# A change to a kernel

A Trainium2 kernel in raw Bass. Each change is traced through the code before it is run; then its result is given, and at the end why.

## The inputs

From the reference program:

~~~python
kernel_name = 'mk_perceiver_d2_seqx_r8_75a08e'
~~~

The reference program's inputs, by name, type and shape:

~~~text
x: float32 [8, 32, 256]
ctx_2048: float32 [8, 512, 256]
mask_BxS2_bk0: bool [8, 512]
L0_xattn_ln_w: float32 [256]
L0_xattn_ln_b: float32 [256]
L0_xattn_wq: float32 [2048, 256]
L0_xattn_wq_scale: float32 []
L0_xattn_q_in_scale: float32 [256]
L0_xattn_wqx: float32 [2048, 256]
L0_xattn_wqx_scale: float32 []
L0_xattn_qx_in_scale: float32 [256]
L0_xattn_wk: float32 [1024, 256]
L0_xattn_wk_scale: float32 []
L0_xattn_k_in_scale: float32 [256]
L0_xattn_wv: float32 [1024, 256]
L0_xattn_wv_scale: float32 []
L0_xattn_v_in_scale: float32 [256]
L0_xattn_w_kv_x: float32 [2048, 256]
L0_xattn_qln_w: float32 [128]
L0_xattn_qln_b: float32 [128]
L0_xattn_kln_w: float32 [128]
L0_xattn_kln_b: float32 [128]
L0_xattn_qxln_w: float32 [128]
L0_xattn_qxln_b: float32 [128]
L0_xattn_kxln_w: float32 [128]
L0_xattn_kxln_b: float32 [128]
L0_xattn_wproj: float32 [256, 4096]
L0_xattn_proj_w_scale: float32 []
L0_xattn_proj_in_scale: float32 []
L0_xattn_proj_smooth: float32 [4096]
L0_attn_Wxproj: float32 [129, 256]
L0_attn_Winproj: float32 [64, 256]
L0_attn_Woutproj: float32 [256, 64]
L0_attn_conv_w: float32 [256, 1, 4]
L0_attn_conv_b: float32 [256]
L0_attn_A_log: float32 [64]
L0_attn_D: float32 [256]
L0_ffn_Wr: float32 [256, 8]
L0_ffn_Wg: float32 [8, 256, 256]
L0_ffn_Wu: float32 [8, 256, 256]
L0_ffn_Wd: float32 [8, 256, 256]
L1_attn_Wq: float32 [256, 256]
L1_attn_Wk: float32 [256, 64]
L1_attn_Wv: float32 [256, 64]
L1_attn_Wo: float32 [256, 256]
L1_ffn_lut: float32 [16]
L1_ffn_gate_idx: int32 [688, 256]
L1_ffn_up_idx: int32 [688, 256]
L1_ffn_down_idx: int32 [256, 688]
~~~

## The kernel

This version passes the check below. Parts that the changes do not touch are left out, as marked.

~~~python
from contextlib import ExitStack
import concourse.bass as bass
from concourse import mybir
fp32 = mybir.dt.float32
fp32r = mybir.dt.float32r
bf16 = mybir.dt.bfloat16
u16 = mybir.dt.uint16
u8 = mybir.dt.uint8
i32 = mybir.dt.int32
ALU = mybir.AluOpType
ACT = mybir.ActivationFunctionType
AX = mybir.AxisListType.X
DS = bass.DynSlice
B, S, C, NK = 8, 32, 256, 512
T = B * S
TT, CT, KT = T // 128, C // 128, NK // 128
G, HPG, D = 8, 2, 128
NH = G * HPG
# ... lines 19 to 38 left out
NVEC = _n
CONST, _n = {}, 0
for _name, _w in [("ident", 128), ("ones", 128), ("center", 128), ("mixed", S), ("cos", S), ("sin", S), ("iota", LUTN)]:
    CONST[_name] = slice(_n, _n + _w)
    _n += _w
NCONST = _n
FRONT, LOOP, LAST, TAIL, LATE = range(5)
WORDS = [
    ("consts", NCONST, FRONT, LATE), ("vec", NVEC, FRONT, LATE), ("small", 936, FRONT, LATE),
    ("x", TT * C, FRONT, LATE), ("A_first", NH * C, FRONT, TAIL),
    ("A_last", NH * C, FRONT, LOOP), ("ctxT_ring", 2 * CT * NK, FRONT, LAST), ("ctx_ring", 2 * KT * C, FRONT, LAST),
    ("wkT", CT * G * D, FRONT, LOOP), ("wvT", CT * G * D, FRONT, LAST), ("wkc", G * C, FRONT, LOOP),
    ("ctx_hi0", CT * NK, FRONT, LOOP), ("beta", NH * T, FRONT, LAST), ("A_hi", CT * NK, FRONT, LAST),
    ("sq", 512, FRONT, LAST), ("qfront", 1024, FRONT, LAST),
    ("gu_a", 2 * 2 * CT * C, LAST, TAIL, "wkT"), ("gu_b", 2 * 2 * CT * C, LAST, TAIL, "wkc"),
    ("ssmw", 4 * CT * SSM + C + CT * NE, LAST, TAIL, "ctx_hi0"), ("down", NE * CT * C, LAST, TAIL, "A_last"),
    ("wch", 2 * CT * 1024, FRONT, FRONT), ("zu", NH * T, FRONT, FRONT), ("catc", NH * T, FRONT, FRONT),
# ... lines 56 to 62 stand in the diff
    ("idx", NLUT // 4, LOOP, LATE), ("low_bit", NLUT // 4, LOOP, LATE),
    ("keysT", CT * B * NK, TAIL, LATE), ("mask", 2 * TT * NK, TAIL, LATE),
    ("h", TT * C, TAIL, LATE), ("hT", CT * T, TAIL, LATE), ("maskraw", TT * NK // 4, TAIL, TAIL),
    ("hpad", CT * B * (S + 3), TAIL, TAIL),
    ("moe", 2 * 2 * CT * T, TAIL, TAIL), ("gu_hi", 2 * 2 * CT * C, TAIL, TAIL),
    ("hT_hi", CT * T, TAIL, TAIL), ("hT_lo", CT * T, TAIL, TAIL),
    ("ffn", 2 * IT * T, LATE, LATE), ("rot", 2 * 512 + 2 * 2 * 128 + 2 * 256 + 2 * C, LATE, LATE),
    ("rotact", 4 * 1024, LATE, LATE), ("probs", 2 * TT * NK, LATE, LATE),
]
def place():
    at, done = {}, []
    for name, words, first, last, *over in WORDS:
        words += -words % 8
        near = sorted((p, p + w) for p, w, a, z in done if a <= last and z >= first)
        spot = at[over[0]] if over else 0
        for p, q in near:
            if p - spot >= words:
# ... lines 80 to 85 left out
for _n in (0, 1):
    RING += [(f"turn{_n}", 4, "act"), (f"beta{_n}", 1, "act"), (f"A{_n}", 8, "act")]
RING += [("turn2", 4, "act"), ("turn3", 4, "act"), ("scores3", 1, "dve"), ("turn4", 4, "act"), ("mix3", 4, "act"),
         ("mix4", 4, "act")]
RING_AT, RING_OWNER = {}, []
for _name, _w, _who in RING:
    RING_AT[_name] = len(RING_OWNER)
    RING_OWNER += [_who] * _w
def reads(who, upto):
    return RING_OWNER[:upto].count(who)
ZORDER = [0, 1, 2, 3, 4]
def build(nc, io, out):
    ctx = ExitStack()
    with ctx:
        at, words = place()
        size = {name: w for name, w, *_ in WORDS}
        size["A"], at["A"] = size["A_first"] + size["A_last"], at["A_first"]
        def tensor(name, dtype):
            with ExitStack() as stack:
                if at[name]:
# ... lines 106 to 112 stand in the diff
        def sem(name):
            return ctx.enter_context(nc.semaphore(name))
        def buf(name, *dims, skip=0, dtype=fp32):
            n = 1
            for d in dims:
                n *= d
            wide = {fp32: 1, fp32r: 1, i32: 1, bf16: 2, u8: 4}[dtype]
            v = tensors[name, dtype if dtype == fp32r else fp32][:, skip:skip + -(-n // wide)]
            if dtype not in (fp32, fp32r):
                v = v.bitcast(dtype)
            if len(dims) == 2:
                return v.rearrange("p (a b) -> p a b", a=dims[0])
            if len(dims) == 3:
                return v.rearrange("p (a b c) -> p a b c", a=dims[0], b=dims[1])
            return v
        def bank(n, *dims):
            v = PS[:, n * 512:(n + 1) * 512]
            if len(dims) == 2:
                return v[:, 0:dims[0] * dims[1]].rearrange("p (a b) -> p a b", a=dims[0])
            if len(dims) == 3:
                return v[:, 0:dims[0] * dims[1] * dims[2]].rearrange("p (a b c) -> p a b c", a=dims[0], b=dims[1])
            return v
# ... lines 135 to 139 left out
        ident, ones = const("ident"), const("ones")
        _at = [0]
        def small(*dims):
# ... lines 143 to 145 left out
            v = buf("small", *dims, skip=_at[0])
# ... lines 147 to 152 left out
        ssq, krs0, krs = small(2, KT, G), small(KT, G), small(2, KT, G)
        kvar, knt, eps = small(KT, G), small(KT, G), small(1)
        mcol, mbeta, mshift, offset = small(4), small(4), small(4), small(B, 4)
# ... lines 156 to 168 left out
        ld_const, ld_x, ld_wkn, ld_wkT, ld_wvT = (sem(n) for n in ("ld_const", "ld_x", "ld_wkn", "ld_wkT", "ld_wvT"))
        ld_chunk = [sem("ld_chunk0"), sem("ld_chunk1")]
        ld_wpc, ld_wpx = sem("ld_wpc"), sem("ld_wpx")
        ld_idx = [sem("ld_idx0"), sem("ld_idx1"), sem("ld_idx2")]
        dve_step, act_step, pool_step = sem("dve_step"), sem("act_step"), sem("pool_step")
        ln_var, ln_rstd, ln_done = sem("ln_var"), sem("ln_rstd"), sem("ln_done")
        low_full, low_read = sem("low_full"), sem("low_read")
        u_ready = sem("u_ready")
        catc_ready = sem("catc_ready")
        wpx_hi_ready, wpx_split = sem("wpx_hi_ready"), sem("wpx_split")
        wk_hi_ready, wk_split = sem("wk_hi_ready"), sem("wk_split")
        ctx_hi_ready, ctx_split, A_hi_ready, A_split = (sem(n) for n in ("ctx_hi_ready", "ctx_split", "A_hi_ready",
                                                                         "A_split"))
        z_act, deviations, y_core = (sem(n) for n in ("z_act", "deviations", "y_core"))
        xs_ready, wk_centered, bk_ready = sem("xs_ready"), sem("wk_centered"), sem("bk_ready")
        proj_full, proj_read = sem("proj_full"), sem("proj_read")
        z_ready = sem("z_ready")
        ring_full = sem("ring_full")
        ring_read = {"act": sem("ring_read_act"), "dve": sem("ring_read_dve")}
        shifted_core, exp_core, weights_core = (sem(n) for n in ("shifted_core", "exp_core", "weights_core"))
        core_full, core_added = sem("core_full"), sem("core_added")
        eps_ready, loop_over = sem("eps_ready"), sem("loop_over")
        ld_ctxT, ld_ctx = [sem("ld_ctxT0"), sem("ld_ctxT1")], [sem("ld_ctx0"), sem("ld_ctx1")]
        kx_full, sq_ready, krstd_ready, krs_ready, beta_turned = (sem(n) for n in ("kx_full", "sq_ready", "krstd_ready",
                                                                                   "krs_ready", "beta_turned"))
        st_full, scaled, sum_read, mxf_ready, tr_full, m_ready, mb_full = (sem(n) for n in (
# ... lines 195 to 200 stand in the diff
        class Steps:
            def __init__(self, eng, s):
                self.eng, self.s, self.base, self.k = eng, s, 0, 0
            def __call__(self, ins):
                ins.then_inc(self.s, 1)
                self.k += 1
                self.eng.wait_ge(self.s, self.base + self.k)
            def loop(self, i, first, per):
                self.start, self.per, self.first = self.base + self.k, per, first
                self.base, self.k = (i - first) * per + self.start, 0
            def over(self, turns):
                assert self.k == self.per, self.k
                self.base, self.k = self.start + turns * self.per, 0
        def newton(dve, step, r, r0, v, t):
            step(nc.vector.tensor_tensor(t, r0, r0, ALU.mult))
            step(nc.vector.scalar_tensor_tensor(t, t, -0.5, v, ALU.mult, ALU.mult))
            step(nc.vector.scalar_tensor_tensor(r, t, 1.5, r0, ALU.add, ALU.mult))
# ... lines 218 to 232 left out
        def token_norm(dve, step, src, dst, k):
            stats(dve, step, TT, [src[:, j, :] for j in range(TT)], k)
            for j in range(TT):
                last = nc.vector.tensor_scalar(dst[:, j, :], src[:, j, :], mv[:, j, 0:1], rs[:, j:j + 1],
                                               ALU.subtract, ALU.mult)
            return last
        y_bf = buf("qfront", 1024, dtype=bf16)
        m_bf = buf("qfront", 1024, skip=512, dtype=bf16)
        catc_flat = [buf("catc", 4 * T, skip=4 * T * n) for n in range(4)]
        y_q, e_q, m_q = (buf("qtmp", 512, skip=256 * i, dtype=bf16) for i in range(3))
        t_q = buf("qtmp", 512, skip=768)
        def round_fp8(step, n, dst):
# ... lines 245 to 248 left out
            return nc.vector.tensor_tensor(dst, dst, m_bf[:, 0:n], ALU.subtract)
        wkn = buf("raw", G * C, skip=2048)
        wkc = buf("wkc", G, C)
        wkT, wvT = buf("wkT", CT, G * D), buf("wvT", CT, G * D)
        wch = [buf("wch", CT, 1024), buf("wch", CT, 1024, skip=2048)]
        wpc = buf("zu", NH, C)
        raw = [buf("raw", TT, 1024), buf("raw", TT, 1024, skip=2048)]
        RAW_SLOT = {0: 0, 1: 1, 2: 0, 3: 1, 4: 0}
        lnT, xs = buf("lnT", CT, T), buf("xs", 4, CT, T)
        zlnT, uT, kT, v = buf("zu", 8, T), buf("zu", 8, T, skip=8 * T), buf("kT", G, T), buf("v", TT, 1024)
        zq = [zlnT, buf("xs", 8, T)]
        at_s = [buf("attn", 16, 32, skip=1024 * n) for n in range(2)]
        at_p = [buf("attn", 16, 32, skip=1024 * n + 512) for n in range(2)]
        y_all = [buf("wch", 8, T, skip=2048 + 1024 * n, dtype=bf16) for n in range(2)]
        bk = wide[:, 0:32]
        catc = buf("catc", NH, T)
        assert at["A_last"] == at["A_first"] + NH * C
        A = buf("A", B, CT, NH * S)
        beta = buf("beta", 4, T)
        ctxT = [buf("ctxT_ring", CT, NK), buf("ctxT_ring", CT, NK, skip=CT * NK)]
        keysr = [buf("ctx_ring", KT, C), buf("ctx_ring", KT, C, skip=KT * C)]
        sS = [buf("s", KT, NK), buf("s", KT, NK, skip=KT * NK)]
# ... lines 271 to 276 stand in the diff
        lutt = buf("luttmp", 3, CT * IPAD)
        low_bit = buf("low_bit", 3, CT * IPAD, dtype=u8)
        idx_raw = buf("luttmp", 3, CT * IPAD, dtype=i32)
        lutw = buf("lutw", 3, CT * IPAD)
        wpx = buf("A_first", NH, C)
        wpx_lo, wpx_hi = buf("A_first", NH, C, dtype=fp32r), buf("beta", NH, C, dtype=fp32r)
        betaT = buf("qfront", 4, T)
        wk_hi, wk_lo = buf("wkc", CT, G * D, dtype=fp32r), buf("wkT", CT, G * D, dtype=fp32r)
        ctx_hi = [buf("ctx_hi0", CT, NK, dtype=fp32r), buf("ctx_hi1", CT, NK, dtype=fp32r)]
        ctx_lo = [buf("ctxT_ring", CT, NK, skip=k * CT * NK, dtype=fp32r) for k in range(2)]
        A_hi = buf("A_hi", CT, NK, dtype=fp32r)
        A_lo = buf("A", B, CT, NH * S, dtype=fp32r)
        SCALE = D ** -0.5
        def score_bank(b, t, *dims):
            return bank((2, 3, 2, 3)[t] if isinstance(b, int) and b == 0 else (2, 3, 7, 2)[t], *dims)
        busy = consts[:, 0:256].bitcast(bf16)
        def keep_clock(n, nb):
            for _ in range(n):
                nc.tensor.matmul(bank(nb), busy[:, 0:128], busy, start=True, stop=True)
        def loop_pe(pe, turn, mix_core, scores_core):
            def step(b, k, pair=None, prev=True, more=True, late_pair=None):
# ... lines 298 to 308 left out
                if late_pair is not None:
# ... lines 310 to 312 left out
                    keys(b + 1, 1 - k, range(2, KT))
                elif more:
                    keys(b + 1, 1 - k)
            def scores(b, k):
                pe.wait_ge(ctx_split, b + 1)
                pe.wait_ge(A_split, b + 1)
                if not (isinstance(b, int) and b < 2):
                    pe.wait_ge(sum_read, b - 1)
                for t in range(KT):
                    if t == 1 and isinstance(b, int) and b == 0:
                        pe.wait_ge(low_read, 1)
                    elif t == 1 and isinstance(b, int) and b == B - 1:
                        pe.wait_ge(v_read, B - 1)
                    elif t == 1 and k == 0:
                        pe.wait_ge(v_read, b - 1)
                    if t == 2 and isinstance(b, int) and b == 1:
                        pe.wait_ge(core_added, 1)
                    if isinstance(b, int) and b == 0:
                        if t > 1:
                            pe.wait_ge(scaled, t - 1)
                    elif t == 3:
                        pe.wait_ge(scaled, 4 * b + 1)
                    lo = A_lo[:, b, :, :] if isinstance(b, int) else A_lo[:, DS(b, 1), :, :].rearrange(
                        "p o c m -> p (o c) m")
                    product(score_bank(b, t), k, t, A_hi, lo).then_inc(st_full, 1)
            def keys(b, k, tiles=range(KT)):
                pe.wait_ge(ctx_split, b + 1)
                for t in tiles:
                    n = 4 * b + t
                    for hf in range(2):
                        if not (isinstance(b, int) and n == 0):
# ... lines 344 to 354 left out
            def maxima(b):
                pe.wait_ge(mxf_ready, b + 1)
                if not (isinstance(b, int) and b == 0):
                    pe.wait_ge(shifted, b)
                for j in range(4):
                    last = nc.tensor.transpose(bank(4, 4, 128)[:, j, :], mx[:, j * 128:j * 128 + 128], ident)
                last.then_inc(tr_full, 1)
            def spread(b):
                pe.wait_ge(m_ready, b + 1)
                for j in range(4):
                    last = nc.tensor.transpose(bank(4, 4, 128)[:, j, :], mshift[:, j:j + 1].broadcast_to([128, 128]), ident)
                last.then_inc(mb_full, 1)
            def mix(b, k, c):
                if c == 0:
                    pe.wait_ge(p_ready, b + 1)
                    pe.wait_ge(ld_ctx[k], 8 * (b - k) + 16)
                    if not (isinstance(b, int) and b == 0):
                        pe.wait_ge(px_ready, 2 * b)
                for t in range(KT):
                    last = nc.tensor.matmul(bank(5 + c), keysr[k][:, t, c * 128:c * 128 + 128], sS[k][:, t, :],
# ... lines 375 to 383 stand in the diff
                o = bank(7, TT, C)
                for part in parts:
                    pe.wait_ge(catc_ready, part + 1)
                    for i in range(4 * part, 4 * part + 4):
                        for j in range(TT):
                            last = nc.tensor.matmul(o[:, j, :], catc[:, i, j * 128:j * 128 + 128], wpc[:, i, :],
                                                    start=i == 0 and j == 0, stop=i == NH - 1, skip_group_check=True)
                if i == NH - 1:
                    last.then_inc(core_full, 1)
            def project_out(j, heads, after):
                pe.wait_ge(catx_ready, after)
                for i in heads:
                    if j == 0 and i % 4 == 0:
                        pe.wait_ge(wpx_split, i // 4 + 1)
                    cat = catx[:, i, j * 128:j * 128 + 128]
                    nc.tensor.matmul(bank(j)[:, 0:C], cat, wpx_hi[:, i, :], start=i == 0, stop=False)
                    last = nc.tensor.matmul(bank(j)[:, 0:C], cat, wpx_lo[:, i, :], start=False, stop=i == NH - 1)
                if i == NH - 1:
                    last.then_inc(proj_out, 1)
            def values(p, hf):
# ... lines 404 to 406 left out
                else:
                    pe.wait_ge(scaled, 28 if isinstance(p, int) and p == 2 else 8 * p + 16)
                for g in range(4 * hf, 4 * hf + 4):
                    for c in range(CT):
                        last = nc.tensor.matmul(bank(3 if hf else 7)[:, (g % 4) * 128:(g % 4 + 1) * 128],
                                                wvT[:, c, g * D:(g + 1) * D], px[:, c, 2 * g:2 * g + 2, :],
# ... lines 413 to 421 left out
            keys(0, 0, range(2, KT))
# ... lines 423 to 429 left out
            keys(1, 1, range(2, KT))
# ... lines 431 to 436 left out
            def values_of(k, nb, groups):
                for g in groups:
                    for c in range(CT):
                        last = nc.tensor.matmul(bank(nb)[:, g * 64:(g + 1) * 64], wvT[:, c, g * D:(g + 1) * D],
                                                px[:, c, 2 * g:2 * g + 2, k * S:(k + 1) * S],
# ... lines 442 to 445 left out
            pe.wait_ge(sq_ready, 8 * B)
# ... lines 447 to 458 left out
        def split_A(act, b):
            if b:
                act.wait_ge(st_full, 4 * b)
            nc.scalar.activation(A_hi, A[:, b, :, :], ACT.Copy).then_inc(A_hi_ready, 1)
        def loop_act(act, self_step, read_queries, core_exponentials, smooth):
            def split_context(b, k):
                act.wait_ge(ld_ctxT[k], 8 * (b - k) + 16)
                nc.scalar.activation(ctx_hi[k], ctxT[k], ACT.Copy).then_inc(ctx_hi_ready, 1)
            def squares(b, k, t):
                n = 4 * b + t
                if t == 0 and not (isinstance(b, int) and b < 2):
                    act.wait_ge(krs_ready, b - 1)
                for hf in range(2):
                    act.wait_ge(kx_full, 2 * n + hf + 1)
                    if not (isinstance(b, int) and n == 0):
                        act.wait_ge(sq_ready, 2 * n + hf - 1)
                    for g in range(4):
                        last = nc.scalar.activation(sq[:, (4 * hf + g) * D:(4 * hf + g + 1) * D],
                                                    bank(hf)[:, g * D:(g + 1) * D], ACT.Square,
                                                    accum_out=ssq[:, k, t, 4 * hf + g:4 * hf + g + 1])
                    last.then_inc(sq_ready, 1)
            def key_rstd(b, k):
                act.wait_ge(sq_ready, 8 * b + 8)
                if not (isinstance(b, int) and b == 0):
                    act.wait_ge(krs_ready, b)
                self_step(nc.scalar.activation(krs0, ssq[:, k], ACT.Ln, scale=1.0 / D, bias=eps))
                nc.scalar.activation(krs0, krs0, ACT.Exp, scale=-0.5).then_inc(krstd_ready, 1)
            def step(b, k, prev=True, more=True, next_context=True):
                if more:
                    split_A(act, b + 1)
                if b:
# ... lines 490 to 495 stand in the diff
                if more:
                    for t in range(KT):
                        squares(b + 1, 1 - k, t)
                    key_rstd(b + 1, 1 - k)
                exponentials(b, k)
# ... lines 501 to 506 stand in the diff
                nc.scalar.activation(R, R, ACT.Exp, scale=-1.0).then_inc(r_ready, 1)
            squares(0, 0, 0)
            core_exponentials(0)
            read_queries()
            squares(0, 0, 1)
            smooth(0)
            core_exponentials(1)
            squares(0, 0, 2)
            split_context(1, 1)
# ... lines 516 to 521 stand in the diff
            step(3, 1)
            act.wait_ge(ld_wpx, 16)
            act.wait_ge(beta_turned, 1)
            for i in range(4):
                nc.scalar.activation(wpx_hi[:, 4 * i:4 * i + 4, :], wpx[:, 4 * i:4 * i + 4, :], ACT.Copy)\
                    .then_inc(wpx_hi_ready, 1)
            step(4, 0)
            step(5, 1)
            step(6, 0, next_context=False)
            step(7, 1, more=False, next_context=False)
            inverse(7)
            nc.scalar.activation(nt[:, 31:32], nt[:, 0:1], ACT.Copy).then_inc(loop_over, 1)
        LUT_STEPS = 6
        def leaf(act, k, m):
            if k == 0:
                act.wait_ge(bits_ready, m + 1)
            elif k == 1:
# ... lines 539 to 560 left out
        def lo_of_A(dve, b):
            dve.wait_ge(A_hi_ready, b + 1)
            nc.vector.tensor_tensor(A_lo[:, b, :, :], A[:, b, :, :], A_hi, ALU.subtract).then_inc(A_split, 1)
        def lo_of_context(dve, b, k):
            dve.wait_ge(ctx_hi_ready, b + 1)
            nc.vector.tensor_tensor(ctx_lo[k], ctxT[k], ctx_hi[k], ALU.subtract).then_inc(ctx_split, 1)
        def loop_dve(dve, self_step, quantize_core):
            def score_tiles(b, k):
                for t in range(KT):
# ... lines 570 to 573 left out
                    nc.vector.tensor_tensor(sS[k][:, t, :].rearrange("p (g q) -> p g q", g=G), score_bank(b, t, G, 64),
                                            krs[:, k, t, :].unsqueeze(2).broadcast_to([128, G, 64]), ALU.mult)\
                        .then_inc(scaled, 1)
                    if t > 0:
                        dve.wait_ge(scaled, n + 1)
                        top = nc.vector.tensor_tensor(mx, sS[k][:, 0, :] if t == 1 else mx, sS[k][:, t, :], ALU.max)
                        if t < KT - 1:
                            self_step(top)
                        else:
                            top.then_inc(mxf_ready, 1)
            def split_weights():
                for i in range(4):
                    dve.wait_ge(wpx_hi_ready, i + 1)
                    nc.vector.tensor_tensor(wpx_lo[:, 4 * i:4 * i + 4, :], wpx[:, 4 * i:4 * i + 4, :],
                                            wpx_hi[:, 4 * i:4 * i + 4, :], ALU.subtract).then_inc(wpx_split, 1)
            def step(b, k, pair=None, next_context=True, late_pair=None):
                score_tiles(b, k)
# ... lines 591 to 596 stand in the diff
                if pair is not None:
                    read_values(pair, 0)
                    quantize_values(pair, 0)
                if next_context:
                    lo_of_context(dve, b + 2, k)
                if b == 4:
                    split_weights()
                term(dve, b - 1, 1)
                if pair is not None:
                    read_values(pair, 1)
                    quantize_values(pair, 1)
                term(dve, b - 1, 2)
                if late_pair is not None:
                    for hf in range(2):
                        read_values(late_pair, hf)
                        quantize_values(late_pair, hf)
                key_scale(b + 1, 1 - k)
# ... lines 614 to 636 left out
            def turn_beta():
                dve.wait_ge(catc_ready, 2)
                self_step(nc.vector.transpose(betaT.rearrange("p j t -> p (j t)"), beta.rearrange("p j t -> p (j t)")))
                nc.vector.tensor_copy(offset, betaT.rearrange("p j (b s) -> p b j s", b=B)[:, :, :, 0])\
                    .then_inc(beta_turned, 1)
                dve.wait_ge(beta_turned, 1)
            def key_scale(b, k):
                dve.wait_ge(sq_ready, 8 * b + 8)
                self_step(nc.vector.tensor_scalar(kvar, ssq[:, k], 1.0 / D, EPS, ALU.mult, ALU.add))
                dve.wait_ge(krstd_ready, b + 1)
                self_step(nc.vector.tensor_tensor(knt, krs0, krs0, ALU.mult))
                self_step(nc.vector.scalar_tensor_tensor(knt, knt, -0.5, kvar, ALU.mult, ALU.mult))
                nc.vector.scalar_tensor_tensor(krs[:, k], knt, 1.5, krs0, ALU.add, ALU.mult).then_inc(krs_ready, 1)
                dve.wait_ge(krs_ready, b + 1)
            def sums(b, k):
                dve.wait_ge(p_ready, b + 1)
                if not (isinstance(b, int) and b == 0):
# ... lines 654 to 659 stand in the diff
                self_step(nc.vector.tensor_tensor(mbeta, mcol, offset[:, b, :], ALU.add))
                nc.vector.tensor_tensor(mshift, mbeta, offset[:, b, :], ALU.subtract).then_inc(m_ready, 1)
            def shift(b, k):
                dve.wait_ge(mb_full, b + 1)
                nc.vector.tensor_tensor(sS[k], sS[k], bank(4).unsqueeze(1).broadcast_to([128, KT, 512]), ALU.subtract)\
                    .then_inc(shifted, 1)
            def normalise(b, k):
                dve.wait_ge(r_ready, b + 1)
                nc.vector.scalar_tensor_tensor(nm, bank(2), -1.0, R, ALU.mult, ALU.mult).then_inc(sum_read, 1)
                dve.wait_ge(sum_read, b + 1)
                self_step(nc.vector.scalar_tensor_tensor(R, nm, 2.0, R, ALU.add, ALU.mult))
                dve.wait_ge(pctx, 2 * b + 2)
                if k == 0 and not (isinstance(b, int) and b == 0):
                    dve.wait_ge(v_full, b)
                for c in range(CT):
                    nc.vector.tensor_tensor(px[:, c, :, k * S:(k + 1) * S], bank(5 + c, NH, S),
                                            R.rearrange("p (a q) -> p a q", a=NH), ALU.mult).then_inc(px_ready, 1)
# ... lines 677 to 682 left out
            def quantize_values(p, hf):
# ... lines 684 to 686 left out
                dst = catx[:, heads, DS(2 * S * p, 2 * S)]
                self_step(nc.vector.tensor_scalar(e_q.bitcast(u16), y_q.bitcast(u16), 0x7F80,
                                                  None, ALU.bitwise_and))
                self_step(nc.vector.tensor_scalar(m_q, e_q, FP8_MIN_NORMAL, ROUND, ALU.max,
                                                  ALU.mult))
                self_step(nc.vector.tensor_tensor(t_q, y_q, m_q, ALU.add))
                nc.vector.tensor_tensor(dst, t_q.rearrange("p (a q) -> p a q", a=8),
                                        m_q.rearrange("p (a q) -> p a q", a=8), ALU.subtract)\
                    .then_inc(catx_ready, 1)
            nc.vector.memset(nt[:, 29:30], 0.0).then_inc(v_read, 1)
            first_step()
            dve.wait_ge(bits_ready, 3)
            step(1, 1)
            step(2, 0)
            step(3, 1, pair=0)
            step(4, 0)
            step(5, 1, pair=1)
            step(6, 0, next_context=False, late_pair=2)
# ... lines 705 to 710 stand in the diff
            dve.wait_ge(core_added, 1)
            def quantize_heads(b, nb, heads):
                n = heads.stop - heads.start
                y, e, m, t = (v[:, 0:n * S] for v in (y_q, e_q, m_q, t_q))
                self_step(nc.vector.tensor_tensor(y.rearrange("p (a q) -> p a q", a=n), bank(nb, NH, S)[:, heads, :],
                                                  inv_smooth[:, NH + heads.start:NH + heads.stop].unsqueeze(2)
                                                  .broadcast_to([128, n, S]), ALU.mult))
                self_step(nc.vector.tensor_scalar(y, y, FP8_MAX, -FP8_MAX, ALU.min, ALU.max))
                self_step(nc.vector.tensor_scalar(e.bitcast(u16), y.bitcast(u16), 0x7F80, None, ALU.bitwise_and))
                self_step(nc.vector.tensor_scalar(m, e, FP8_MIN_NORMAL, ROUND, ALU.max, ALU.mult))
                self_step(nc.vector.tensor_tensor(t, y, m, ALU.add))
                nc.vector.tensor_tensor(catx[:, heads, b * S:(b + 1) * S], t.rearrange("p (a q) -> p a q", a=n),
                                        m.rearrange("p (a q) -> p a q", a=n), ALU.subtract).then_inc(catx_ready, 1)
            term(dve, LUT_STEPS, 0)
            term(dve, LUT_STEPS, 1)
            dve.wait_ge(r_ready, 8)
            self_step(nc.vector.scalar_tensor_tensor(nm, bank(2), -1.0, R, ALU.mult, ALU.mult))
            self_step(nc.vector.scalar_tensor_tensor(R, nm, 2.0, R, ALU.add, ALU.mult))
            dve.wait_ge(pctx, 15)
            nc.vector.tensor_tensor(px[:, 0, :, S:2 * S], bank(5, NH, S), R.rearrange("p (a q) -> p a q", a=NH),
# ... lines 731 to 734 left out
            for hf in range(2):
                heads = slice(8 * hf, 8 * hf + 8)
                nc.vector.tensor_tensor(px[:, 1, heads, S:2 * S], bank(6, NH, S)[:, heads, :],
# ... lines 738 to 748 left out
        keysT_all, keys_all = buf("keysT", CT, B, NK), buf("keys", B, KT, C)
        o_ = [0]
        def ssm(*dims):
# ... lines 752 to 754 left out
            view = buf("moe", *dims, skip=o_[0])
            o_[0] += n
            return view
        w_ssm, w_ssmo = buf("ssmw", CT, 4 * SSM), buf("ssmw", C, skip=4 * CT * SSM)[0:SSM, :]
        hpad, xc, diagD = buf("hpad", CT, B, S + 3), ssm(CT, T), ssm(CT, 128)
        sx, sy, sz, su, sa = (ssm(T)[0:SSM, :] for _ in range(5))
        wr = buf("ssmw", CT, NE, skip=4 * CT * SSM + C)
        assert o_[0] <= 2 * 2 * CT * T, o_
        wgu = [buf(name, 2, CT * C, skip=2 * k * CT * C) for name in ("gu_a", "gu_b") for k in range(2)]
        wdn = buf("down", NE, CT * C)
        wgu_lo = [buf(name, 2, CT * C, skip=2 * k * CT * C, dtype=fp32r) for name in ("gu_a", "gu_b") for k in range(2)]
        wgu_hi = [buf("gu_hi", 2, CT * C, skip=2 * k * CT * C, dtype=fp32r) for k in range(2)]
        hT_hi, hT_lo = buf("hT_hi", CT, T, dtype=fp32r), buf("hT_lo", CT, T, dtype=fp32r)
        hT_hi_ready, hT_split, gu_hi_ready, gu_split = (sem(n) for n in (
            "hT_hi_ready", "hT_split", "gu_hi_ready", "gu_split"))
        sg = [buf("moe", CT, T, skip=2 * k * CT * T) for k in range(2)]
        am = [buf("moe", CT, T, skip=(2 * k + 1) * CT * T) for k in range(2)]
        mask = buf("mask", TT, NK)
        negm = buf("mask", TT, NK, skip=TT * NK)
        mask_u8 = buf("maskraw", TT, NK, dtype=u8)
        mask_raw = buf("maskraw", TT, NK // 4, dtype=i32)
        pr = buf("probs", TT, NK)
        pT = buf("probs", TT, KT * 128, skip=TT * NK)
        r_ = [0]
        def rot(*dims):
# ... lines 780 to 782 left out
            view = buf("rot", *dims, skip=r_[0])
# ... lines 784 to 787 left out
        kr, kt2 = buf("rotact", T, skip=2048), buf("rotact", T, skip=2304)
        vr = buf("rotact", TT, 256, skip=2560)
        rs_ = buf("probs", 32, 32)
        rp_ = buf("rotact", 32, 32, skip=3072)
        oT = buf("probs", 2, T, skip=1024)
        sgf, hm = buf("ffn", IT, T), buf("ffn", IT, T, skip=IT * T)
        ld_w = {n: sem("ld_" + n) for n in ("ssm", "keysT", "keys", "mask", "rot")}
        ld_e, ld_down = [sem(f"ld_experts{n}") for n in range(4)], sem("ld_down")
        first_ready, x_ready, turned, hT_ready, diag_d, hpad_zero = (sem(n) for n in (
            "first_ready", "x_ready", "turned", "hT_ready", "diag_d", "hpad_zero"))
        ssm_p, conv_ready, ssm_x, soft_in, soft_out, decay, hm_ready, ssm_out_full = (sem(n) for n in (
            "ssm_p", "conv_ready", "ssm_x", "soft_in", "soft_out", "decay", "hm_ready", "ssm_out_full"))
        route_full, gap_ready, gap_exp, gu_full, silu_ready, act_ready, down_full, moe_added = (sem(n) for n in (
            "route_full", "gap_ready", "gap_exp", "gu_full", "silu_ready", "act_ready", "down_full", "moe_added"))
        mask_ready, sc_full, sc_shift, sc_exp, pt_full, pt_ready, read_full = (sem(n) for n in (
            "mask_ready", "sc_full", "sc_shift", "sc_exp", "pt_full", "pt_ready", "read_full"))
        qkv_full, rot_ready, v_ready, rsc_full, rsc_shift, rsc_exp, rp_ready, rmix_full, oT_ready, wo_full = (
            sem(n) for n in ("qkv_full", "rot_ready", "v_ready", "rsc_full", "rsc_shift", "rsc_exp", "rp_ready",
                             "rmix_full", "oT_ready", "wo_full"))
        ffn_full, ffn_silu, ffn_ready, ffn_out, stored = (sem(n) for n in (
            "ffn_full", "ffn_silu", "ffn_ready", "ffn_out", "stored"))
        oT_ready_act, pt_ready_act = sem("oT_ready_act"), sem("pt_ready_act")
# ... lines 810 to 822 left out
        def tail_sync(sp):
# ... lines 824 to 838 left out
            for b in range(B):
# ... lines 840 to 855 left out
        def tail_pe(pe):
# ... lines 857 to 899 left out
            def gate_up(n):
# ... lines 901 to 909 left out
                for i in range(2):
                    o = bank(gate_bank(n) + i, CT, T)
                    for m in range(CT):
                        for c in range(CT):
# ... lines 914 to 918 left out
                            nc.tensor.matmul(o[:, m, t], wgu_hi[k][:, i, w], hT_hi[:, c, t], start=c == 0, stop=False)
                            nc.tensor.matmul(o[:, m, t], wgu_hi[k][:, i, w], hT_lo[:, c, t], start=False, stop=False)
                            last = nc.tensor.matmul(o[:, m, t], wgu_lo[e % 4][:, i, w], hT_hi[:, c, t],
# ... lines 922 to 958 left out
            def turn_probs(j):
                pe.wait_ge(sc_exp, j + 1)
                for t in range(KT):
                    last = nc.tensor.transpose(bank(PROBED[j], KT, 128)[:, t, :], pr[:, j, t * 128:t * 128 + 128], ident)
                last.then_inc(pt_full, 1)
            def read_mix(j):
                pe.wait_ge(pt_ready_act, j + 1)
                for t in range(KT):
                    for b in range(4 * j, 4 * j + 4):
                        q0 = 32 * (b % 4)
                        last = nc.tensor.matmul(bank(READ[j])[q0:q0 + 32, 0:C], pT[:, j, t * 128 + q0:t * 128 + q0 + 32],
                                                keys_all[:, b, t, :], start=t == 0, stop=t == KT - 1,
# ... lines 971 to 973 left out
            pe.wait_ge(ld_w["keysT"], 16 * B)
# ... lines 975 to 978 left out
            pe.wait_ge(ld_w["keys"], 16 * B)
# ... lines 980 to 1080 left out
        def tail_act(act, step):
# ... lines 1082 to 1087 left out
            for c in range(CT):
                last = nc.scalar.activation(diagD[:, c, :], ident, ACT.Copy, scale=col("ssm_d", c))
# ... lines 1090 to 1092 left out
            step(nc.scalar.activation(negA[0:SSM, :], negA[0:SSM, :], ACT.Copy, scale=-1.0))
# ... lines 1094 to 1096 left out
            nc.scalar.activation(sy, sy, ACT.Ln, bias=ones[0:SSM, 0:1]).then_inc(soft_out, 1)
            act.wait_ge(soft_in, 1)
            nc.scalar.activation(sa, sx, ACT.Exp, scale=negA[0:SSM, :]).then_inc(decay, 1)
            def hi_of_experts(e):
# ... lines 1101 to 1103 left out
                nc.scalar.activation(wgu_hi[e % 2], wgu[e % 4], ACT.Copy).then_inc(gu_hi_ready, 1)
# ... lines 1105 to 1107 left out
            for j in range(TT):
                t = slice(128 * j, 128 * j + 128)
                act.wait_ge(hT_ready, 2 + j)
                nc.scalar.activation(hT_hi[:, :, t], hT[:, :, t], ACT.Copy).then_inc(hT_hi_ready, 1)
# ... lines 1112 to 1135 left out
            def copy_probs(j):
                act.wait_ge(pt_full, j + 1)
                nc.scalar.activation(pT[:, j, :], bank(PROBED[j]), ACT.Copy).then_inc(pt_ready_act, 1)
            def copy_values(j):
                act.wait_ge(qkv_full, 3 * j + 3)
                nc.scalar.activation(vr[:, j, :], bank(VALUED[j])[:, 0:256], ACT.Copy).then_inc(v_ready, 1)
# ... lines 1142 to 1179 left out
        def tail_pool(pool, step):
            add_terms(pool, LUT_STEPS)
            pool.wait_ge(ld_w["mask"], 16 * B)
# ... lines 1183 to 1187 left out
        def tail_dve(dve, step):
            def norm():
                dve.wait_ge(x_ready, XC["ssm"])
                stats(dve, step, TT, [x[:, j, :] for j in range(TT)], 9)
                for j in range(TT):
                    nc.vector.tensor_scalar(h[:, j, :], x[:, j, :], mv[:, j, 0:1], rs[:, j:j + 1],
                                            ALU.subtract, ALU.mult).then_inc(ln_done, 1)
# ... lines 1195 to 1199 left out
            def first_normal(j):
                dve.wait_ge(ln_rstd, 8 + j)
                newton(dve, step, rs[:, j:j + 1], rs0[:, j:j + 1], var[:, j:j + 1], nt[:, j:j + 1])
                nc.vector.tensor_scalar(h[:, j, :], x[:, j, :], mv[:, j, 0:1], rs[:, j:j + 1], ALU.subtract, ALU.mult)\
# ... lines 1204 to 1229 left out
            xcv = xc.rearrange("p c (b s) -> p c b s", b=B)
# ... lines 1231 to 1250 left out
            step(nc.vector.memset(sa.rearrange("p (b s) -> p b s", b=B)[:, :, 0:1], 0.0))
            step(nc.vector.tensor_tensor_scan(sy, sa, su, 0.0, ALU.mult, ALU.add))
            nc.vector.tensor_tensor(sz, sy, bank(2)[0:SSM, T:2 * T], ALU.mult).then_inc(hm_ready, 1)
            def lo_of_experts(e):
                dve.wait_ge(gu_hi_ready, e + 1)
                nc.vector.tensor_tensor(wgu_lo[e % 4], wgu[e % 4], wgu_hi[e % 2], ALU.subtract).then_inc(gu_split, 1)
# ... lines 1257 to 1262 left out
            for j in range(TT):
                t = slice(128 * j, 128 * j + 128)
                dve.wait_ge(hT_hi_ready, 1 + j)
                nc.vector.tensor_tensor(hT_lo[:, :, t], hT[:, :, t], hT_hi[:, :, t], ALU.subtract).then_inc(hT_split, 1)
# ... lines 1267 to 1281 left out
            nc.vector.tensor_tensor(gate2[:, 1, :], top[:, 1, :], top[:, 0, :], ALU.subtract).then_inc(gap_ready, 1)
# ... lines 1283 to 1314 left out
            def half_normal(k, j):
                dve.wait_ge(ln_rstd, 2 * k + 5 + j)
                newton(dve, step, rs[:, j:j + 1], rs0[:, j:j + 1], var[:, j:j + 1], nt[:, j:j + 1])
                nc.vector.tensor_scalar(h[:, j, :], x[:, j, :], mv[:, j, 0:1], rs[:, j:j + 1], ALU.subtract, ALU.mult)\
# ... lines 1319 to 1397 left out
            def rotary_shift(j):
# ... lines 1399 to 1403 left out
                nc.vector.tensor_tensor(rs_[:, m, :], rs_[:, m, :], amax[:, m].unsqueeze(2).broadcast_to([128, 16, 32]),
                                        ALU.subtract).then_inc(rsc_shift, 1)
# ... lines 1406 to 1454 left out
        def _(sp):
# ... lines 1456 to 1460 left out
            sp.dma_start(wkT, io["wkT"]).then_inc(ld_wkT, 16)
# ... lines 1462 to 1494 left out
        def _(pe):
# ... lines 1496 to 1533 left out
            def cross_queries(n):
                pe.wait_ge(ring_read["act"], reads("act", RING_AT[f"turn{n}"] + 4))
                pe.wait_ge(bk_ready, 1)
                o, by_quadrant = bank(ring(f"beta{n}")), zlnT.rearrange("p (j q) t -> p q j t", q=4)
# ... lines 1538 to 1541 left out
                for i in range(8):
                    g, c = i // CT, i % CT
                    nc.tensor.matmul(bank(ring(f"A{n}", i)), wkc[:, 4 * n + g, c * 128:c * 128 + 128],
# ... lines 1545 to 1596 left out
        def _(act):
# ... lines 1598 to 1600 left out
            def read_ring(name, i, dst, **kw):
                u = RING_AT[name] + i
                act.wait_ge(ring_full, u + 1)
                nc.scalar.activation(dst, bank(4 + u % 4, *dst.shape[1:]) if len(dst.shape) > 2 else bank(4 + u % 4),
                                     ACT.Copy, **kw).then_inc(ring_read["act"], 1)
            def read_chunk(n, quarters=range(4)):
                for q in quarters:
# ... lines 1608 to 1616 left out
                    nc.scalar.activation(dst[:, j, hf * 512:hf * 512 + 512], bank(q), ACT.Copy,
                                         scale=col("w_scale", VARIANT[n])).then_inc(proj_read, 1)
            def cross_queries(n):
                read_ring(f"beta{n}", 0, beta[:, 2 * n:2 * n + 2, :])
                for i in range(8):
                    g, c = i // CT, i % CT
                    u, h0 = RING_AT[f"A{n}"] + i, 8 * n + 2 * g
                    act.wait_ge(ring_full, u + 1)
                    nc.scalar.activation(A[:, :, c, h0 * S:(h0 + 2) * S].rearrange("p b (h s) -> p b h s", h=2),
                                         bank(4 + u % 4, 2, B, S).rearrange("p h b s -> p b h s"), ACT.Copy)\
# ... lines 1627 to 1643 left out
            for i in range(4):
                read_ring("center", i, wkc[:, 2 * i:2 * i + 2, :])
# ... lines 1646 to 1658 left out
            nc.scalar.activation(wk_hi, wkT, ACT.Copy).then_inc(wk_hi_ready, 1)
# ... lines 1660 to 1662 left out
            nc.scalar.activation(ctx_hi[0], ctxT[0], ACT.Copy).then_inc(ctx_hi_ready, 1)
# ... lines 1664 to 1674 left out
            def smooth(n):
                act.wait_ge(ring_full, RING_AT[f"mix{n + 3}"] + 4)
                for i in range(8):
                    src = PS[:, 2048:4096].rearrange("p (b g j h q) -> p g h b j q", b=4, g=4, j=TT, h=HPG)[:, i // 2, i % 2]
                    hd = 8 * n + i
                    last = nc.scalar.activation(y_all[n][:, i, :].rearrange("p (j b q) -> p b j q", j=TT, b=4), src,
                                                ACT.Copy, scale=inv_smooth[:, hd:hd + 1])
# ... lines 1682 to 1684 left out
                nc.scalar.activation(nt[:, 31:32], nt[:, 0:1], ACT.Copy).then_inc(ring_read["act"], 4)
# ... lines 1686 to 1694 left out
        def _(dve):
# ... lines 1696 to 1704 left out
            step(nc.vector.tensor_tensor(lut_gap, table[:, :, 1], table[:, :, 0], ALU.subtract))
# ... lines 1706 to 1729 left out
            heads = wkT.rearrange("p c (g d) -> p (c g) d", g=G)
            step(nc.vector.tensor_reduce(nt[:, 0:CT * G], heads, AX, ALU.add))
            step(nc.vector.tensor_scalar(nt[:, 0:CT * G], nt[:, 0:CT * G], 1.0 / D, None, ALU.mult))
            nc.vector.tensor_tensor(heads, heads, nt[:, 0:CT * G].unsqueeze(2).broadcast_to([128, CT * G, D]),
                                    ALU.subtract).then_inc(wk_centered, 1)
            def norm_heads(n):
# ... lines 1736 to 1743 left out
                step(nc.vector.tensor_tensor(mv[:, :, 1], st[:, :, 1], st[:, :, 4], ALU.subtract))
# ... lines 1745 to 1761 left out
            def read_turn_cross(n):
                u0 = RING_AT[f"turn{n}"]
                if n:
                    dve.wait_ge(ring_full, RING_AT[f"A{n - 1}"] + 8)
# ... lines 1766 to 1780 left out
            nc.vector.tensor_tensor(wk_lo, wkT, wk_hi, ALU.subtract).then_inc(wk_split, 1)
            lo_of_context(dve, 0, 0)
            norm_heads(4)
            def core_scores(low):
# ... lines 1785 to 1794 left out
                nc.vector.tensor_tensor(at_s[low], at_s[low], amax[:, 0:16].unsqueeze(2).broadcast_to([128, 16, 32]),
                                        ALU.subtract).then_inc(shifted_core, 1)
# ... lines 1797 to 1816 left out
def kernel(**inputs):
# ... lines 1818 to 1840 left out
    inv = 1.0 / 10000.0 ** (np.arange(0, 8, 2, dtype=f32) / f32(8))
    ang = (np.arange(S, dtype=f32)[None, :] * np.where(d < 8, inv.astype(f32)[np.minimum(d // 2, 3)], 0)[:, None]).astype(f32)
# ... lines 1843 to 1845 left out
    consts = np.ascontiguousarray(np.concatenate([
        np.eye(128), np.ones((128, 128)), np.eye(128) - 1.0 / D, mixed, cos, sin,
# ... lines 1848 to 1869 left out
    arrays = {
# ... lines 1871 to 1873 left out
        "wkT": tiles(wkv[:1024].T), "wvT": tiles(wkv[1024:].T), "wproj": tiles(a[X + "wproj"].T),
        "ctxT": ctx.reshape(B, NK, CT, 128).transpose(0, 3, 2, 1), "ctx": ctx.reshape(B, KT, 128, C).transpose(0, 2, 1, 3),
# ... lines 1876 to 1886 left out
    for name, v in arrays.items():
        v = np.ascontiguousarray(v)
        sent["in_" + name] = v
        io[name] = nc.dram_tensor("in_" + name, v.shape, mybir.dt.from_np(v.dtype), kind="ExternalInput").ap()
# ... lines 1891 to 1893 left out
    return r.results[0]["out_x"].transpose(1, 0, 2).reshape(B, S, C)
~~~

## The check

Each version is built for the chip and then run in the instruction-level simulator with its race detector on. The run must end, and the outputs must be finite and agree with the reference within bounds. A version can fail by a data race, a semaphore race, a deadlock, NaN or inf, wrong values, a read of memory that it has not written, or a refusal by the build. The simulator fills memory that was never written with NaN and refuses most reads of bytes that still belong to an earlier tile. The race detector takes semaphore waits and drains, with what follows from them, as order. Queue order serves between TensorE's matmuls and transposes, except in the row-tile case below; on another engine it does not order a compute instruction's write after an earlier compute instruction's read, whatever the distance. It also counts as data races, when nothing orders them, two engines on one PSUM bank and 32-partition quadrant, reads included; two matmuls from different row tiles of one tiling mode into one bank and quadrant; and two Pool instructions in which different Q7 cores both read or both write the same 16 partitions, the cores being counted from each operand's start partition. A wait on an engine's compute instruction covers its earlier compute instructions. Most reads of SBUF or PSUM bytes last written under another tensor's name are refused, padding included.

## Change 1, to the kernel above

~~~diff
--- before.py
+++ after.py
@@ -56,7 +56,7 @@
     ("raw", 2 * TT * 1024, FRONT, FRONT), ("xs", 4 * CT * T, FRONT, FRONT), ("lnT", CT * T, FRONT, FRONT),
     ("kT", G * T, FRONT, FRONT), ("v", TT * 1024, FRONT, FRONT), ("attn", 4 * 512, FRONT, FRONT),
     ("s", 2 * KT * NK, LOOP, LAST, "wch"), ("catx", NH * T, LOOP, LAST, "zu"),
-    ("px", CT * NH * 64, LOOP, LAST, "catc"), ("qtmp", 1280, LOOP, LAST, "catc"),
+    ("px", CT * NH * 64, LOOP, LAST, "catc"), ("qtmp", 1280, LOOP, LAST, "catc"), ("sum_hi", 512 + 128, LOOP, LAST, "catc"),
     ("vecs", 5 * NK, LOOP, LAST, "raw"), ("ctx_hi1", CT * NK, LOOP, LAST, "raw"),
     ("keys", B * KT * C, TAIL, LATE, "catc"),
     ("lutw", NLUT, LOOP, LATE, "xs"), ("luttmp", 3 * CT * IPAD, LOOP, LATE),
@@ -106,7 +106,7 @@
                     stack.enter_context(nc.sbuf_tensor(f"below_{name}_{dtype}", [128, at[name]], fp32))
                 return stack.enter_context(nc.sbuf_tensor(f"{name}_{dtype}", [128, size[name]], dtype))
         tensors = {(name, fp32): tensor(name, fp32) for name in size}
-        for name in ("wkc", "wkT", "ctx_hi0", "ctx_hi1", "ctxT_ring", "A_hi", "A", "catx", "A_first", "beta", "gu_a", "gu_b", "gu_hi", "hT_hi",
+        for name in ("sum_hi", "vecs", "wkc", "wkT", "ctx_hi0", "ctx_hi1", "ctxT_ring", "A_hi", "A", "catx", "A_first", "beta", "gu_a", "gu_b", "gu_hi", "hT_hi",
                      "hT_lo"):
             tensors[name, fp32r] = tensor(name, fp32r)
         PS = ctx.enter_context(nc.psum_tensor("PS", [128, 4096], fp32))
@@ -195,6 +195,7 @@
             "st_full", "scaled", "sum_read", "mxf_ready", "tr_full", "m_ready", "mb_full"))
         shifted, p_ready, psum_ready, sum_full, r_ready, pctx, px_ready = (sem(n) for n in (
             "shifted", "p_ready", "psum_ready", "sum_full", "r_ready", "pctx", "px_ready"))
+        ones_ready, psum_hi_ready, psum_split = (sem(n) for n in ("ones_ready", "psum_hi_ready", "psum_split"))
         v_full, v_read, catx_ready, proj_out = (sem(n) for n in ("v_full", "v_read", "catx_ready", "proj_out"))
         idx_ready, bits_ready, lut_leaf, lut_term = (sem(n) for n in ("idx_ready", "bits_ready", "lut_leaf", "lut_term"))
         lut_added = [sem("lut_added0"), sem("lut_added1"), sem("lut_added2")]
@@ -271,6 +272,8 @@
         sq = buf("sq", 1024, dtype=bf16)
         mx, nm, R = buf("vecs", 512), buf("vecs", 512, skip=512), buf("vecs", 512, skip=1024)
         ps2 = buf("vecs", 2, 512, skip=1536)
+        psum_lo, psum_hi = buf("vecs", 512, skip=2048, dtype=fp32r), buf("sum_hi", 512, dtype=fp32r)
+        ones_r = buf("sum_hi", 128, skip=512, dtype=fp32r)
         px = buf("px", CT, NH, 64)
         catx = buf("catx", NH, T, dtype=fp32r)
         idx = buf("idx", 3, CT * IPAD, dtype=u8)
@@ -375,9 +378,16 @@
                                             start=t == 0, stop=t == KT - 1)
                 last.then_inc(pctx, 1)
             def total(b):
-                pe.wait_ge(psum_ready, b + 1)
-                pe.wait_ge(scaled, 4 * KT * 2 - 1 if isinstance(b, int) and b == B - 1 else 4 * b + 7)
-                nc.tensor.matmul(bank(2), ones, ps2[:, 0, :], start=True, stop=True).then_inc(sum_full, 1)
+                if isinstance(b, int) and b == B - 1:
+                    pe.wait_ge(psum_ready, B)
+                    pe.wait_ge(scaled, 4 * B - 1)
+                    nc.tensor.matmul(bank(2), ones, ps2[:, 0, :], start=True, stop=True).then_inc(sum_full, 1)
+                    return
+                pe.wait_ge(ones_ready, 1)
+                pe.wait_ge(psum_split, b + 1)
+                pe.wait_ge(scaled, 4 * b + 7)
+                nc.tensor.matmul(bank(2), ones_r, psum_hi, start=True, stop=False)
+                nc.tensor.matmul(bank(2), ones_r, psum_lo, start=False, stop=True).then_inc(sum_full, 1)
             def project_core(parts):
                 pe.wait_ge(ld_wpc, 16)
                 pe.wait_ge(ring_read["act"], reads("act", RING_AT["mix4"] + 4))
@@ -490,6 +500,7 @@
                     for m in range(3):
                         leaf(act, b - 1, m)
                 if prev:
+                    round_sums(b - 1)
                     inverse(b - 1)
                 if next_context:
                     split_context(b + 2, k)
@@ -501,6 +512,9 @@
             def exponentials(b, k):
                 act.wait_ge(shifted, b + 1)
                 nc.scalar.activation(sS[k], sS[k], ACT.Exp, scale=SCALE).then_inc(p_ready, 1)
+            def round_sums(b):
+                act.wait_ge(psum_ready, b + 1)
+                nc.scalar.activation(psum_hi, ps2[:, 0, :], ACT.Copy).then_inc(psum_hi_ready, 1)
             def inverse(b):
                 act.wait_ge(sum_full, b + 1)
                 self_step(nc.scalar.activation(R, bank(2), ACT.Ln))
@@ -516,6 +530,7 @@
             squares(0, 0, 3)
             key_rstd(0, 0)
             smooth(1)
+            nc.scalar.activation(ones_r, ones, ACT.Copy).then_inc(ones_ready, 1)
             step(0, 0, prev=False)
             step(1, 1)
             step(2, 0)
@@ -591,6 +606,7 @@
                 lo_of_A(dve, b + 1)
                 sums(b - 1, 1 - k)
                 maxima(b)
+                lo_of_sums(b - 1)
                 term(dve, b - 1, 0)
                 shift(b, k)
                 normalise(b - 1, 1 - k)
@@ -654,6 +670,9 @@
                     dve.wait_ge(sum_full, b)
                 self_step(nc.vector.tensor_tensor(ps2, sS[k][:, 0:2, :], sS[k][:, 2:4, :], ALU.add))
                 nc.vector.tensor_tensor(ps2[:, 0, :], ps2[:, 0, :], ps2[:, 1, :], ALU.add).then_inc(psum_ready, 1)
+            def lo_of_sums(b):
+                dve.wait_ge(psum_hi_ready, b + 1)
+                nc.vector.tensor_tensor(psum_lo, ps2[:, 0, :], psum_hi, ALU.subtract).then_inc(psum_split, 1)
             def maxima(b):
                 dve.wait_ge(tr_full, b + 1)
                 self_step(nc.vector.tensor_reduce(mcol, bank(4, 4, 128), AX, ALU.max))
@@ -705,6 +724,7 @@
             score_tiles(7, 1)
             sums(6, 0)
             maxima(7)
+            lo_of_sums(6)
             shift(7, 1)
             normalise(6, 0)
             sums(7, 1)
~~~

### Trace

1. The hunks in order.
 - WORDS gains `sum_hi`, 512+128 words, LOOP to LAST, preferred spot `catc`.
 - fp32r views are made of `sum_hi` and `vecs`.
 - Three semaphores are added: `ones_ready`, `psum_hi_ready`, `psum_split`.
 - New views: `psum_lo` (vecs 2048..2560), `psum_hi` (sum_hi 0..512), `ones_r` (sum_hi 512..640).
 - `total` becomes two fp32r matmuls into bank 2 for b < 7; the old form stays for b = 7.
 - ACT gains `round_sums(b-1)` before `inverse(b-1)`.
 - ACT writes `ones_r` once, after `smooth(1)` and before `step(0, 0)`.
 - DVE gains `lo_of_sums(b-1)` after `maxima(b)`, and `lo_of_sums(6)` near the end.

2. Space for `psum_lo`. `vecs` has 5*512 = 2560 words. `mx`, `nm` and `R` take 0..1536 and `ps2` takes 1536..2560. Does `psum_lo` at 2048 overlap live data? It lies on `ps2[:, 1, :]`. That half is last read by the add `ps2[:, 0, :] + ps2[:, 1, :]` of `sums(b)`, which raises `psum_ready`. `lo_of_sums` waits for `psum_hi_ready` b+1, and ACT raises that only after `psum_ready` b+1, so the write follows the read. The next `sums` writes `ps2` again after `dve.wait_ge(sum_full, b)`, which PE raises on the second matmul, the reader of `psum_lo`. Closed by that wait. The fp32 read of `ps2[:, 1, :]` comes after an fresh fp32 write of both halves, so the view's name does not matter there.

3. `psum_hi` reuse. `round_sums(b)` overwrites `psum_hi`, which PE reads in `total(b-1)` and DVE reads in `lo_of_sums(b-1)`. ACT first waits `psum_ready` b+1. That increment follows DVE's wait on `sum_full` b, hence both matmuls of `total(b-1)`, which themselves waited on `psum_split` b. Ordered through DVE.

4. Deadlock question for b = 1. DVE runs `sums(0)`, `maxima(1)`, `lo_of_sums(0)`. ACT in `step(1, 1)` runs `split_A`, leaves, `round_sums(0)`, which waits `psum_ready` 1. `lo_of_sums(0)` needs ACT only as far as that. `maxima(1)` needs PE's transposes, and `total(0)` needs `psum_split` 1. Whether PE issues `total(0)` before `maxima(1)` or `spread(1)` is in lines 298 to 308, which are left out; transposes queued behind `total(0)` would stall `maxima(1)`. The printed lines do not show that cycle, so nothing is claimed here.

5. Bank 2 and counts. `pe.wait_ge(scaled, 4 * b + 7)` is the old general value; for b = 7 the old constant `4 * KT * 2 - 1` is 31 and the new `4 * B - 1` is also 31. The first matmul has start=True and the second start=False over the same 512 columns, one full bank, so accumulation works. `psum_split` reaches 7 for b = 0..6, which matches `total(6)`. `round_sums(6)` runs in ACT `step(7, 1, ...)` with prev defaulting to True, and `lo_of_sums(6)` pairs with it.

6. Operands. `ones_r` is [128,128], `psum_hi` and `psum_lo` are [128,512], all fp32r as both sides of the matmuls, written by ACT and DVE through fp32r views. That is the form `wk_hi`/`wk_lo` use. 1.0 is exact after rounding.

7. Where does `sum_hi` land? `catc` has 16*256 = 4096 words. `px` is 2*16*64 = 2048 words and `qtmp` 1280, both preferring `catc`: px 0..2048, qtmp 2048..3328. Starting from catc's address the first gap for 640 words is 3328..3968, inside `catc`. Part of `place` is left out, but the preference starts the search there and `catc`, being FRONT only, does not block a LOOP tensor. So `psum_hi` is catc words 3328..3840 (heads 13 and 14) and `ones_r` is 3840..3968, the first half of head 15.

8. Is `catc` dead when `ones_r` is written? PE's `project_core` reads `catc[:, i, ...]` for i up to 15, after `pe.wait_ge(catc_ready, part + 1)`; part 3 is heads 12..15, `catc_flat[3]`, words 3072..4096. Those heads come from `y_all[1]`, which `smooth(1)` writes: `hd = 8 * n + i` with n = 1 gives heads 8..15. So DVE quantizes part 3 only after `smooth(1)` has produced its source.

9. `ones_r` is the ACT instruction printed directly after the call of `smooth(1)`, with no wait of its own on `catc_ready`, `core_full` or `core_added`. DVE's write of part 3 (several vector ops in `round_fp8`) therefore happens at or after the time ACT copies the ones. ACT cannot be after it, since no printed wait holds ACT back, and any semaphore raised by `smooth(1)` comes before the `ones_r` copy and does not cover it. The ACT write and DVE's write of head 15, and PE's read of head 15, touch the same bytes.

10. Could DVE be ordered behind the copy some other way? `lo_of_A(dve, 1)` waits `A_hi_ready` 2, raised by `split_A(act, 1)` in `step(0, 0)`, after the copy. If the left-out `first_step` puts part 3 after that, the two writes are ordered. In that case `catc` overwrites the ones, since `scores(1)` waits `core_added` 1 at t = 2, and `total(0)` follows `sums(0)` in step 1. The matmul would then read `ones_r` bytes last written under `catc`. So the hidden order chooses the form of failure, not whether there is one.

11. `psum_hi` on heads 13 and 14 is first written by `round_sums(0)` after `psum_ready` 1, once `sums(0)` has run on DVE. `qtmp` and `px` first uses are late as well. These come after DVE's step 0 work, so `ones_r` is the bad one.

12. Weighing: the copy into `ones_r` is early by a whole part of the core projection. With the printed lines nothing orders ACT's write with DVE's write and PE's read of `catc` head 15, which is a data race and would be met before `total(0)` reads. The fallback, if the hidden `first_step` orders them, is the refused read of step 10. The forecast is a data race.

Verdict before the run: it fails with a data race (chance of passing: 4 in 100).

### Result

The version read memory that it had not written, or went out of bounds.

~~~text
RuntimeError: Attempt to read data for sbuf tensor sum_hi_dt.float32r (id: 118) accessed memory that's potentially conflicting with
  - catc_dt.float32 (line 107, 
~~~

## Trying a fix

Step 10 found it: `sum_hi_dt.float32r` is read where `catc_dt.float32` wrote last, in `ones_r` over head 15; the message is cut after "line 107,". A repair must copy the ones after `catc` dies. `round_sums(0)` already follows `psum_ready` 1, needing no further wait.

~~~diff
--- before.py
+++ after.py
@@ -516,4 +516,6 @@
                 act.wait_ge(psum_ready, b + 1)
                 nc.scalar.activation(psum_hi, ps2[:, 0, :], ACT.Copy).then_inc(psum_hi_ready, 1)
+                if b == 0:
+                    nc.scalar.activation(ones_r, ones, ACT.Copy).then_inc(ones_ready, 1)
             def inverse(b):
                 act.wait_ge(sum_full, b + 1)
@@ -531,5 +533,4 @@
             key_rstd(0, 0)
             smooth(1)
-            nc.scalar.activation(ones_r, ones, ACT.Copy).then_inc(ones_ready, 1)
             step(0, 0, prev=False)
             step(1, 1)
~~~

`scores(1)` waits `core_added` 1 at t = 2, and `sums(0)` follows the score tiles of step 1, so `psum_ready` 1 puts the copy behind every use of `catc`. `total(0)` still waits `ones_ready` 1, raised once. ACT gains no wait, and `total(0)` already waits `psum_split` 1, which needs the `psum_hi_ready` 1 raised just before the copy, hence no new cycle. The remaining risk is a fault hidden so far: left-out PE order, or the tail load of `keys` over `sum_hi`. Passing is likely. Chance of passing: 87 in 100.

The patched version passed the check.

The pass confirms that the copy in `round_sums(0)` cures the refused read; it was not run on a chip. That `psum_ready` 1 lies "behind every use of `catc`" rests partly on left-out lines: those that raise `core_added`, and the wait of `score_tiles`. The patch gives up having the ones ready before the loop, so `total(0)` now waits for a copy made in ACT's `step(1, 1)`. The try says that a repair "must copy the ones after `catc` dies", which is too strict: giving `ones_r` words that `catc` does not use would also remove the fault (not run).

## Why change 1 failed

The rule that decides comes from the check: most reads of bytes last written under another tensor's name are refused, even where the two writes are ordered. The copy into `ones_r` came before the last write of `catc` head 15, and `total` then read those bytes. `psum_hi` is not the operand at fault, since it is written afresh after `psum_ready`. Before the change `total` read `ones` from `consts`, which is live from FRONT to LATE and which no printed line overwrites.

A chip would be harmed (not run): the matmul would multiply by quantised `catc` values instead of ones, giving wrong sums for b = 0..6.

The trace in hindsight. Step 10 had the reported fault, and step 12 ranked it as a fallback. The fault in step 12 is its conclusion, "which is a data race". The printed lines indeed do not order the two writes, but that does not show them unordered in the whole kernel: step 10 had just shown that a later ACT increment, `A_hi_ready` 2 in `step(0, 0)`, covers the copy, and that DVE's wait for it might come first in lines left out. Step 9 holds an unsupported inference: "ACT cannot be after it, since no printed wait holds ACT back" does not follow, because the lack of a wait leaves the order open. For the same reason its "therefore happens at or after the time ACT copies the ones" does not follow either.

The printed lines made the stale read certain wherever `catc` came last, while the race needed the two writes to be unordered, and that order was not established. Which of the two would be reported hung on that order, in lines left out, so the refused read should not have been ranked as a mere fallback.

The message reports no race. The patched version does not have the early copy, and its pass shows neither fault.

To carry over. When a constant is written once into space shared with an older buffer, find the last write and last read of that buffer and check that the constant comes after both. If waits put the overwrite after the constant's write, rank the stale read first; if nothing orders the two writes, the race is met before that read.
